# A change to a kernel

A Trainium2 kernel in raw Bass. Each change is traced through the code before it is run; then its result is given, and at the end why.

## The inputs

From the reference program:

~~~python
kernel_name = 'mk_prb_d1_jaxref_r4_f24f47'
~~~

The reference program's inputs, by name, type and shape:

~~~text
L0_attn_x: float32 [16, 1024, 256]
L0_attn_w_qkv: float32 [768, 256]
L0_attn_b_qkv: float32 [768]
L0_attn_w_out: float32 [256, 256]
L0_attn_b_out: float32 [256]
L0_ffn_base_w: float32 [256, 256]
L0_ffn_base_b: float32 [256]
L0_ffn_lora_A: float32 [256, 8]
L0_ffn_lora_B: float32 [8, 8, 256]
L0_ffn_router_w: float32 [8, 256]
L0_ffn_router_b: float32 [8]
~~~

## The kernel

This version passes the check below. Parts that the changes do not touch are left out, as marked.

~~~python
from contextlib import ExitStack
import concourse.bass as bass
from concourse import mybir
B, T, D, H, DH = 16, 1024, 256, 16, 16
E, R = 8, 8
SCALING = 2.0
EPS = 1e-5
SCORE_SCALE = DH ** -0.5
P = 128
BLK = T // P
KD = D // P
HALF = T // 2
QH = 4
QUADS = H // QH
VC = DH + 1
NML = R + E
PARTS = 3
STACK = 6 * DH
STACK_DMAS = 6
MROWS = STACK + PARTS
Q_PART_ROW, K_PART_ROW = (2, 1, 0), (0, 1, 2)
MASKED = -1e30
REGIONS = []
PV_UNITS = []
for _half in range(2):
    for _kind, _j in [("A", j) for j in range(4 * _half + 1)] + [("B", 4 * _half + 1), ("C", 4 * _half + 2)]:
        _n = 1 if _kind == "C" else 2
        PV_UNITS.append((_half, _kind, _j, list(range(len(REGIONS), len(REGIONS) + _n))))
        REGIONS += [(_kind, _half, _j, 2 * a) for a in range(_n)]
NREG = len(REGIONS)
SLOTS = NREG * QUADS
MASK_REGIONS = [r for r, (kind, half, j, _) in enumerate(REGIONS) if j >= 4 * half]
EXP_RING, MAX_RING, PT_RING, LAG = 3, 3, 12, 3
PV_AT = [(u[3][-1] + LAG) % NREG for u in PV_UNITS]
HALF_END = [max(u[3][-1] for u in PV_UNITS if u[0] == h) for h in range(2)]
MAX_BANKS = []
for _i in range(BLK):
    _c0 = min(_i + 1, 4) * P
    _n = min(QH, HALF // _c0)
    MAX_BANKS += [(_i, 0, 0, _c0, list(range(a, a + _n))) for a in range(0, QH, _n)]
    if _i >= 4:
        _c1 = (_i - 3) * P
        _n = min(QH, HALF // _c1)
        MAX_BANKS += [(_i, 1, HALF, _c1, list(range(a, a + _n))) for a in range(0, QH, _n)]
NMAX = len(MAX_BANKS)
MT_SLOT = 13
assert 2 * NREG % PT_RING == 0 and 2 * NREG % EXP_RING == 0
UNIT = ((18, 21), (27, 28), (34, 35), (41, 42))
T_AT = (5, 8, 10, 12)
TASKS = sorted(
    [(2, "stack3", 3)]
    + [(s, "load_ln", c) for c, s in enumerate((0, 0, 5, 8))] + [(s, "stats", c) for c, s in enumerate((2, 4, 7, 9))]
    + [(s, "norm", c) for c, s in enumerate((4, 7, 9, 11))] + [(s, "T", c) for c, s in enumerate(T_AT)]
    + [(14 + c, "O", c) for c in range(4)] + [(15 + c, "store", c) for c in range(4)] + [(28, "load_x", 0)]
    + [(UNIT[u // 2][u % 2], "QK", u) for u in range(8)]
    + [(e, "rotated", u) for u, (_, e) in enumerate(UNIT)] + [(e + 2, "part0", u) for u, (_, e) in enumerate(UNIT)]
    + [(e + 2, "left0", u) for u, (_, e) in enumerate(UNIT)] + [(e + 4, "part1", u) for u, (_, e) in enumerate(UNIT)]
    + [(e + 4, "left1", u) for u, (_, e) in enumerate(UNIT)] + [(e + 5, "write", u) for u, (_, e) in enumerate(UNIT)]
    + [(s, "V", i) for i, s in enumerate((23, 26, 32, 33, 39, 50, 51, 52))]
    + [(48, "stack", 0), (50, "stack", 1), (58, "stack", 2)]
    + [(53, "gate_logits", 0), (54, "gate_exp", 0), (56, "gates", 0), (58, "GT", 0)] + [(49 + 2 * c, "bias", c) for c in range(4)]
    + [(s, "F", c) for c, s in enumerate((60, 63, 68, 69))]
)
LOAD = {"O": (0.9, 0.7), "stats": (0.0, 1.0), "norm": (0.0, 0.5), "T": (0.9, 0.0), "QK": (1.8, 1.4), "V": (1.0, 0.6),
        "gates": (0.0, 1.2), "gate_logits": (0.0, 0.3), "GT": (0.9, 0.0), "F": (2.6, 0.7)}
PV_LOAD = {"A": 1.8, "B": 1.9, "C": 1.0}
MAX_WINDOWS = [(0, 13), (13, 31), (31, 49), (53, 67)]
def spread_max():
    load = [[0.5, 0.9 if s % NREG == 6 else 0.0] for s in range(SLOTS)]
    for s, k, _ in TASKS:
        for n in range(2):
            load[s][n] += LOAD.get(k, (0.0, 0.0))[n]
    for g in range(QUADS):
        for _, k, _, regions in PV_UNITS:
            load[g * NREG + (regions[-1] + LAG) % NREG][0] += PV_LOAD[k]
    table = [(s // NREG, range(0)) for s in range(SLOTS)]
    for g, (start, end) in enumerate(MAX_WINDOWS):
        count = [0] * SLOTS
        for _ in range(NMAX):
            s = min(range(start, end), key=lambda n: (max(load[n][0] + 0.28, load[n][1] + 0.62) - max(load[n]), max(load[n])))
            count[s] += 1
            load[s][0] += 0.28
            load[s][1] += 0.62
        for s in range(start, end):
            table[s] = (g, range(sum(count[:s]), sum(count[:s + 1])))
    return table
MAX_AT = spread_max()
BANK_KINDS = ("O", "T", "QK", "V", "GT", "F", "MT")
MTS = [(18 * g + MT_SLOT, "MT", g) for g in range(QUADS)]
BANK_ORDER = [(k, i) for s, k, i in sorted(TASKS + MTS, key=lambda x: (x[0], x[1] == "MT")) if k in BANK_KINDS]
NBANK = len(BANK_ORDER)
PERIOD0_ORDER = [x for x in BANK_ORDER if x[0] != "O"]
LAST_ORDER = [x for x in BANK_ORDER if x[0] == "O" or x in [("MT", g) for g in range(QUADS - 1)]]
FIRST_ORDER = [("T", c) for c in range(4)] + [("QK", u) for u in range(8)] + [("V", i) for i in range(BLK)]
FIRST_ORDER += [("GT", 0)] + [("F", c) for c in range(4)] + [("MT", -1)]
NFIRST = len(FIRST_ORDER)
END_BASE = NFIRST - 4 + NBANK * (B - 1) + len(LAST_ORDER)
def attention_ffn_block(nc, x_in, wqk_in, bqk_in, wv_in, bv_in, base_in, wout_in, lora_in, bo_in, bb_in, cos_in, sin_in, out):
    f32, bf16 = mybir.dt.float32, mybir.dt.bfloat16
    ALU, ACT, AX = mybir.AluOpType, mybir.ActivationFunctionType, mybir.AxisListType.X
    x_blocks = x_in.rearrange("b (n p) d -> b p n d", p=P)
    out_blocks = out.rearrange("b (n p) d -> b p n d", p=P)
    parts_dram = [nc.dram_tensor(f"parts{n}_dram", (2, H, PARTS, DH, T), bf16, kind="Internal").ap() for n in range(2)]
    rsum_dram = nc.dram_tensor("rsum_dram", (2, QH, HALF), f32, kind="Internal").ap()
    with ExitStack() as ctx:
        def sb(name, shape, dt=f32):
            return ctx.enter_context(nc.sbuf_tensor(name, shape, dt))
        def sem(name):
            return ctx.enter_context(nc.semaphore(name))
        wqk = sb("wqk", [P, KD, 4, P])
        bqk = sb("bqk", [P, 4])
        wv = sb("wv", [P, KD, D + NML])
        bv = sb("bv", [P, D + NML])
        base = sb("base", [P, KD, D])
        wout = sb("wout", [P, KD, D])
        lora = sb("lora", [P, 2, D])
        bo = sb("bo", [P, D])
        bb = sb("bb", [P, D])
        cos = sb("cos", [P, T])
        sin = sb("sin", [P, T])
# ... lines 121 to 135 left out
        ks = [sb(f"ks{g}", [MROWS, QH, T], bf16) for g in range(QUADS)]
# ... lines 137 to 150 left out
        oev = sb("oev", [P, 2, HALF])
        su = sb("su", [QH * BLK, P])
        su_inv = sb("su_inv", [QH * BLK, P])
        oc = sb("oc", [P, 2, T])
        sc = sb("sc", [P, T])
        exp_ps = [ctx.enter_context(nc.psum_tensor(f"exp_ps{n}", [P, HALF], f32)) for n in range(EXP_RING)]
        max_ps = [ctx.enter_context(nc.psum_tensor(f"max_ps{n}", [P, HALF], f32)) for n in range(MAX_RING)]
        pv_ps = ctx.enter_context(nc.psum_tensor("pv_ps", [P, HALF], f32))
        misc = ctx.enter_context(nc.psum_tensor("misc", [P, HALF], f32))
        weights_landed = sem("weights_landed")
        ident_ready = sem("ident_ready")
        consts_ready = sem("consts_ready")
        bias_ready = sem("bias_ready")
        pool_steps = sem("pool_steps")
        x_landed = [sem(f"x_landed{n}") for n in range(2)]
        mv_ready = sem("mv_ready")
        stat_steps = sem("stat_steps")
        rstd_steps = sem("rstd_steps")
        xn_ready = sem("xn_ready")
# ... lines 170 to 199 left out
        NHALF = 2 * NREG
        DIAG = 2 * len(MASK_REGIONS)
        def misc_count(b, kind, idx):
            if b is None:
                return FIRST_ORDER.index((kind, idx))
            if is_zero(b):
                return NFIRST + PERIOD0_ORDER.index((kind, idx))
            order = LAST_ORDER if isinstance(b, int) and b == B - 1 else BANK_ORDER
            return NFIRST - 4 + NBANK * b + order.index((kind, idx))
        def misc_of(bb_, kind, idx):
            return misc_count(None, kind, idx) if isinstance(bb_, int) and bb_ == 0 else misc_count(bb_ - 1, kind, idx)
        def is_zero(v):
            return isinstance(v, int) and v == 0
# ... lines 213 to 233 left out
        def has_next(b, g):
            return not (isinstance(b, int) and b == B - 1 and g == QUADS - 1)
        def next_quad(b, g):
            return (b, g + 1) if g < QUADS - 1 else (b + 1, 0)
        def max_before_misc(b, s):
            return 2 + (s % NREG in PV_AT) + any(k in ("O", "QK", "F") for k, _ in tasks_at(b, s))
        def max_banks(b, s):
            return MAX_AT[s][1] if has_next(b, MAX_AT[s][0]) else range(0)
        @block.sync
        def _(sp):
            def load_x(bn, par):
                if not is_zero(bn) and not (isinstance(bn, int) and bn == 1):
                    wait_alone(sp, stored, 64 * (bn - 1))
                sp.dma_start(x[par][:], x_blocks[bn]).then_inc(x_landed[par], 16)
            def load_ln(bn, c):
                if not (is_zero(bn) and c < 2):
                    wait_alone(sp, xn_ready, bn * 4 + c - 1)
                sp.dma_start(x_ln[c % 2][:], x_blocks[bn][:, 2 * c:2 * c + 2, :]).then_inc(ln_landed[c % 2], 16)
            def store(n, bp, par, c):
                wait_alone(sp, misc_drained, n + 1)
                sp.dma_start(out_blocks[bp][:, 2 * c:2 * c + 2, :], x[par][:, 2 * c:2 * c + 2, :]).then_inc(stored, 16)
            def write_parts(bn, par, u):
                qk, half = u // 2, u % 2
                wait_alone(sp, rot_steps, bn * 16 + u * 4 + 4)
                dst = parts_dram[par][qk].rearrange("h p (d e) t -> p h d e t", e=2)[:, :, :, :, half * HALF:(half + 1) * HALF]
                for n in range(PARTS):
                    row = (Q_PART_ROW, K_PART_ROW)[qk][n]
                    sp.dma_start(dst[row], parts[:, n]).then_inc(parts_landed, 16)
            def load_stack(bn, par, g):
                wait_alone(sp, parts_landed, (bn + 1) * 16 * 4 * PARTS)
                if not is_zero(bn):
                    wait_alone(sp, scored, bn * (2 * SLOTS) - 2 * SLOTS + NHALF * (g + 1))
                for st, qk in ((qs[g], 0), (ks[g], 1)):
                    src = parts_dram[par][qk, g * QH:(g + 1) * QH].rearrange("h p r t -> (p r) h t")
                    for row, first_part, last_part in ((0, 0, PARTS), (3 * DH, 1 - qk, PARTS - qk), (5 * DH, 2 - 2 * qk, 3 - 2 * qk)):
                        sp.dma_start(st[row:row + (last_part - first_part) * DH, :, :], src[first_part * DH:last_part * DH]).then_inc(stack_landed[g], 16)
            def max_rows(bt, g):
                wait_alone(sp, mrow_ready, bt * QUADS + g + 1)
                for c in range(PARTS):
                    sp.dma_start(qs[g][STACK + c:STACK + c + 1, :, :], mrow[:, c, :]).then_inc(rows_landed[g], 16)
            def half_out(b, g, half):
                hh = g // 2
                if half == 0 and g % 2 == 0:
                    if not (is_zero(b) and hh == 0):
                        if not is_zero(b):
                            wait_alone(sp, misc_filled, misc_count(b, "O", 3) + 1)
                wait_alone(sp, evacuated, b * 8 + g * 2 + half + 1)
                if half == 0 and not (is_zero(b) and g == 0):
                    wait_alone(sp, recip_ready, b * QUADS + g)
                for a in range(QH):
                    row = (g % 2 * QH + a) * DH
                    sp.dma_start(oc[row:row + DH, hh, half * HALF:(half + 1) * HALF], oev[32 * a:32 * a + DH, half, :]).then_inc(halves_landed[half], 16)
                sp.dma_start(su[half * QH * BLK // 2:(half + 1) * QH * BLK // 2, :],
                             oev[DH:P:32, half, :]).then_inc(halves_landed[half], 16)
            def sums_out(b, g):
                q = b * QUADS + g
                wait_alone(sp, recip_ready, q + 1)
                if not (is_zero(b) and g == 0):
                    wait_alone(sp, sc_landed, q * 32)
                sp.dma_start(rsum_dram.rearrange("f a (c t) -> (f a c) t", t=P), su_inv[:, :]).then_inc(rsum_landed, 16)
                wait_alone(sp, rsum_landed, (q + 1) * 16)
                if g % 2 == 0 and not (is_zero(b) and g == 0):
                    wait_alone(sp, attn_ready, b * 2 + g // 2)
                row = g % 2 * QH * DH
                for half in range(2):
                    sp.dma_start(sc[row:row + QH * DH, half * HALF:(half + 1) * HALF],
                                 rsum_dram[half].unsqueeze(1).broadcast_to([QH, DH, HALF])).then_inc(sc_landed, 16)
            def first():
                load_ln(0, 0)
                load_ln(0, 1)
                for dst, src in ((wqk, wqk_in), (bqk, bqk_in), (cos, cos_in), (sin, sin_in), (wv, wv_in), (base, base_in),
                                 (wout, wout_in), (lora, lora_in), (bv, bv_in), (bo, bo_in), (bb, bb_in)):
                    sp.dma_start(dst[:], src).then_inc(weights_landed, 16)
                load_ln(0, 2)
                load_ln(0, 3)
                load_x(0, 0)
                load_x(1, 1)
                for u in range(4):
                    write_parts(0, 0, u)
                for g in range(3):
                    load_stack(0, 0, g)
                max_rows(0, 0)
            def period(b, par):
                for s in range(SLOTS):
                    g, r = divmod(s, NREG)
                    if g == 0 and r == 3 and not is_zero(b):
                        half_out(b - 1, QUADS - 1, 1)
                    if g == 0 and r == 7 and not is_zero(b):
                        sums_out(b - 1, QUADS - 1)
                    if g > 0 and r == 3:
                        half_out(b, g - 1, 1)
                    if g > 0 and r == 7:
                        sums_out(b, g - 1)
                    if r == 9 and g > 0:
                        half_out(b, g, 0)
                    if g == 1 and r == 1:
                        half_out(b, 0, 0)
                    for kind, idx in tasks_at(b, s):
                        if kind == "stack3":
                            load_stack(b, par, 3)
                        elif kind == "stack":
                            load_stack(b + 1, 1 - par, idx)
                        elif kind == "load_ln":
                            load_ln(b + 1, idx)
                        elif kind == "load_x" and not is_zero(b):
                            load_x(b + 1, 1 - par)
                        elif kind == "store":
                            store(misc_count(b, "O", idx), b - 1, 1 - par, idx)
                        elif kind == "write":
                            write_parts(b + 1, 1 - par, idx)
                    if r == MT_SLOT and has_next(b, g):
                        if g < QUADS - 1:
                            max_rows(b, g + 1)
                        else:
                            max_rows(b + 1, 0)
            def end():
                half_out(B - 1, QUADS - 1, 1)
                sums_out(B - 1, QUADS - 1)
                for c in range(4):
                    store(END_BASE + c, B - 1, 1, c)
                wait_alone(sp, stored, 64 * B)
                wait_alone(sp, rsum_landed, 16 * QUADS * B)
                wait_alone(sp, parts_landed, 16 * 4 * PARTS * B)
            run_periods(sp, first, period, end)
        @block.tensor
        def _(pe):
            def bank_free(n):
                if not is_zero(n):
                    pe.wait_ge(misc_drained, n)
            def nothing():
                pass
            def transposes(bn, c):
                bank_free(misc_of(bn, "T", c))
                pe.wait_ge(xn_ready, bn * 4 + c + 1)
                for k in range(KD):
                    for m in range(2):
                        last = nc.tensor.transpose(misc[:, k * 256 + m * P:k * 256 + (m + 1) * P], xn[c % 2][:, m, k * P:(k + 1) * P], identf[:])
                last.then_inc(misc_filled, 1)
            def project_qk(bn, u, between=nothing):
                bank_free(misc_of(bn, "QK", u))
                tile_, half = 2 * (u // 4) + u % 2, u // 2 % 2
                for k in range(KD):
                    last = nc.tensor.matmul(misc[:, :], wqk[:, k, tile_, :], xnT[:, k, half * HALF:(half + 1) * HALF], start=(k == 0), stop=(k == KD - 1))
                    if k == 0:
                        between()
                last.then_inc(misc_filled, 1)
            def project_v(bn, i):
                bank_free(misc_of(bn, "V", i))
                for k in range(KD):
                    last = nc.tensor.matmul(misc[:, 0:D + NML], xnT[:, k, i * P:(i + 1) * P], wv[:, k, :], start=(k == 0), stop=(k == KD - 1))
                last.then_inc(misc_filled, 1)
            def transpose_gates(bn):
                bank_free(misc_of(bn, "GT", 0))
                pe.wait_ge(gate_steps, bn * 6 + 6)
                for c in range(BLK // 2):
                    last = nc.tensor.transpose(misc[:, c * P:(c + 1) * P], gm[:, 2 * c:2 * c + 2, :, :].rearrange("p n e r -> p (n e r)"), identf[:])
                last.then_inc(misc_filled, 1)
            def ffn(bn, c, between=nothing):
                bank_free(misc_of(bn, "F", c))
                for m in range(2):
                    dst, i = misc[:, m * D:(m + 1) * D], 2 * c + m
                    for k in range(KD):
                        nc.tensor.matmul(dst, xnT[:, k, i * P:(i + 1) * P], base[:, k, :], start=(k == 0), stop=False)
                    last = nc.tensor.matmul(dst, gmT[:, c, :], lora[:, m, :], start=False, stop=True)
                    if m == 0:
                        between()
                last.then_inc(misc_filled, 1)
# ... lines 401 to 411 left out
            def transpose_max(n, q):
                bank_free(n)
                pe.wait_ge(rmax_ready, q + 1)
                nc.tensor.transpose(misc[0:QH * BLK, 0:P], rmax[:].rearrange("p h i -> p (h i)"), identf[:]).then_inc(misc_filled, 1)
            def max_bank(bt, g, m):
                i, _, key0, w, heads = MAX_BANKS[m]
                q = bt * QUADS + g
                if m == 0:
                    pe.wait_ge(stack_landed[g], (bt + 1) * STACK_DMAS * 16)
                if not (is_zero(q) and m < MAX_RING):
                    before = m - MAX_RING if m >= MAX_RING else max(n for n in range(NMAX) if n % MAX_RING == m) - NMAX
                    pe.wait_ge(max_reduced, q * NMAX + before + 1)
                bank = max_ps[m % MAX_RING]
                diag = key0 + w == (i + 1) * P
                for n, h in enumerate(heads):
                    last = nc.tensor.matmul(bank[:, n * w:(n + 1) * w], qs[g][0:STACK, h, i * P:(i + 1) * P], ks[g][0:STACK, h, key0:key0 + w], start=True, stop=not diag)
                    if diag:
                        last = nc.tensor.matmul(bank[:, (n + 1) * w - P:(n + 1) * w], identb[:], maskb[:], start=False, stop=True)
                last.then_inc(max_scored, 1)
            def score_bank(b, g, r, a):
# ... lines 432 to 435 left out
                if at_quad == 0:
                    pe.wait_ge(rows_landed[g], (b + 1) * 48)
                if not (isinstance(n, int) and n < EXP_RING):
                    pe.wait_ge(exped, n - EXP_RING + 1)
                ps = exp_ps[at_quad % EXP_RING]
                if kind == "A":
# ... lines 442 to 450 left out
            def pv_unit(b, par, g, unit):
                half, kind, j, regions = unit
                q0 = b * (2 * SLOTS) + g * NHALF
                if regions[0] == 0 and g == 0:
                    pe.wait_ge(v_ready, b * BLK + BLK)
                pe.wait_ge(exped, q0 + 2 * regions[-1] + 2)
                if j >= 4 * half:
                    pe.wait_ge(masked, (b * QUADS + g) * DIAG + 2 * MASK_REGIONS.index(regions[-1]) + 2)
                if j == 0 and not (is_zero(b) and g == 0 and half == 0):
                    pe.wait_ge(evacuated, (b * QUADS + g) * 2 + half)
                for h in range(QH):
                    if kind == "C":
                        src = pt[(2 * regions[0] + h // 2) % PT_RING]
                        todo = [(h % 2 * 2 * P, j, 2 * P)]
                    else:
                        src = pt[(2 * regions[h // 2] + h % 2) % PT_RING]
                        todo = [(0, j, 0)] if kind == "A" else [(0, j, P), (3 * P, j + 2, 3 * P)]
                    for at, jj, f in todo:
                        last = nc.tensor.matmul(pv_ps[32 * h:32 * h + VC, f:HALF], v_aug[par][:, jj, g * QH + h, :], src[:, at:at + HALF - f],
                                                start=(j == 0), stop=(kind == "C"))
                    if kind != "C" or h % 2 == 1:
                        last.then_inc(pv_done, 1)
            def late_pv(b, par, s):
                g, r = divmod(s - LAG, NREG)
                for unit in PV_UNITS:
                    if unit[3][-1] == r:
                        pv_unit(b, par, g, unit)
            def first():
                pe.wait_ge(ident_ready, 1)
                pe.wait_ge(weights_landed, 16 * 11)
                for c in range(4):
                    transposes(0, c)
                for u in range(8):
                    project_qk(0, u)
                for i in range(BLK):
                    project_v(0, i)
                transpose_gates(0)
                for c in range(4):
                    ffn(0, c)
                pe.wait_ge(consts_ready, 1)
                for m in range(NMAX):
                    max_bank(0, 0, m)
                transpose_max(misc_count(None, "MT", -1), 0)
            def period(b, par):
                for s in range(SLOTS):
                    g, r = divmod(s, NREG)
                    banks = iter(max_banks(b, s))
                    def one_max():
                        for m in banks:
                            max_bank(*next_quad(b, MAX_AT[s][0]), m)
                            return
# ... lines 502 to 516 left out
                            project_qk(b + 1, idx, one_max)
                        elif kind == "V":
                            project_v(b + 1, idx)
                        elif kind == "GT":
                            transpose_gates(b + 1)
                        elif kind == "F":
                            ffn(b + 1, idx, one_max)
                    for m in banks:
                        max_bank(*next_quad(b, MAX_AT[s][0]), m)
                    if r == MT_SLOT and has_next(b, g):
                        transpose_max(misc_count(b, "MT", g), b * QUADS + g + 1)
            def end():
                for s in range(LAG):
                    late_pv(B - 1, 1, SLOTS + s)
                for c in range(4):
                    out_product(END_BASE + c, B - 1, c)
            run_periods(pe, first, period, end)
        @block.scalar
        def _(act):
            def drain_misc(dst, n):
                act.wait_ge(misc_filled, n + 1)
                nc.scalar.activation(dst, misc[:, :] if len(dst.shape) == 2 else misc[:, :].rearrange("p (a n) -> p a n", a=dst.shape[1]), ACT.Copy).then_inc(misc_drained, 1)
            def transposed_rows(bn, c):
                drain_misc(xnT[:, :, c * 256:(c + 1) * 256], misc_of(bn, "T", c))
            def transposed_gates(bn):
                drain_misc(gmT[:, :, :], misc_of(bn, "GT", 0))
            def part(bn, u, n):
                if n == 0 and not (is_zero(bn) and u == 0):
                    act.wait_ge(parts_landed, (bn * 4 + u) * 16 * PARTS)
                act.wait_ge(rot_steps, bn * 16 + u * 4 + (2 if n == 0 else 3))
                nc.scalar.activation(parts[:, n, :, :], rot[:, 2 * n:2 * n + 2, :], ACT.Copy).then_inc(cast_steps, 1)
            def gate_exps(bn):
                act.wait_ge(gate_steps, bn * 6 + 2)
                nc.scalar.activation(gexp[:], glog[:], ACT.Exp).then_inc(gate_exp, 1)
# ... lines 551 to 557 left out
            def evacuate(b, g, half):
                act.wait_ge(pv_done, b * (2 * SLOTS) + g * NHALF + 2 * HALF_END[half] + 2)
                if not (is_zero(b) and g == 0):
                    act.wait_ge(halves_landed[half], (b * QUADS + g) * 80)
                nc.scalar.activation(oev[:, half, :], pv_ps[:, :], ACT.Copy).then_inc(evacuated, 1)
            def first():
                for c in range(4):
                    transposed_rows(0, c)
                for u in range(4):
                    part(0, u, 0)
                    part(0, u, 1)
                gate_exps(0)
                transposed_gates(0)
            def period(b, par):
                for s in range(SLOTS):
                    g, r = divmod(s, NREG)
                    for a in range(2):
                        exp_bank(b, g, r, a)
                    if r == LAG + HALF_END[0] + 1:
                        evacuate(b, g, 0)
                    if r == LAG:
                        if g > 0:
                            evacuate(b, g - 1, 1)
                        elif not is_zero(b):
                            evacuate(b - 1, QUADS - 1, 1)
                    for kind, idx in tasks_at(b, s):
                        if kind == "T":
                            transposed_rows(b + 1, idx)
                        elif kind == "GT":
                            transposed_gates(b + 1)
                        elif kind == "part0":
                            part(b + 1, idx, 0)
                        elif kind == "part1":
                            part(b + 1, idx, 1)
                        elif kind == "gate_exp":
                            gate_exps(b + 1)
            def end():
                evacuate(B - 1, QUADS - 1, 1)
            run_periods(act, first, period, end)
        @block.vector
        def _(dve):
            def statistics(bn, c):
                dve.wait_ge(ln_landed[c % 2], bn * 32 + (c // 2) * 16 + 16)
                for m in range(2):
                    last = nc.vector.bn_stats(bst[:, 2 * c + m, :], x_ln[c % 2][:, m, :])
                last.then_inc(stat_steps, 1)
                wait_alone(dve, stat_steps, bn * 4 + c + 1)
                for i in (2 * c, 2 * c + 1):
                    last = nc.vector.bn_aggr(mv[:, i, :], bst[:, i, :])
                last.then_inc(mv_ready, 1)
            def normalise(bn, c):
                dve.wait_ge(rstd_steps, bn * 8 + c * 2 + 2)
                if not (is_zero(bn) and c < 2):
                    n = misc_of(bn, "T", c - 2) if c >= 2 else misc_of(bn - 1, "F", 3)
                    dve.wait_ge(misc_filled, n + 1)
                for m in range(2):
                    i = 2 * c + m
                    last = nc.vector.tensor_scalar(xn[c % 2][:, m, :], x_ln[c % 2][:, m, :], mv[:, i, 0:1], rstd[:, i:i + 1], ALU.subtract, ALU.mult)
                last.then_inc(xn_ready, 1)
            def rotate(bn, u):
                unit, eo, half, tile_ = u // 2, u % 2, u // 2 % 2, 2 * (u // 4) + u % 2
                dve.wait_ge(misc_filled, misc_of(bn, "QK", u) + 1)
                if eo == 0 and not (is_zero(bn) and unit == 0):
                    dve.wait_ge(rot_steps, bn * 16 + unit * 4)
                cols = slice(half * HALF, (half + 1) * HALF)
                for dst, table, at_end in ((0 + eo, (cos, sin)[eo], False), (2 + eo, (sin, cos)[eo], True)):
                    last = nc.vector.scalar_tensor_tensor(rot[:, dst, :], misc[:, :], bqk[:, tile_:tile_ + 1], table[:, cols], ALU.add, ALU.mult)
                    if not at_end:
                        last.then_inc(rot_in, 1)
                last.then_inc(misc_drained, 1)
            def values(bn, par, i):
                dve.wait_ge(misc_filled, misc_of(bn, "V", i) + 1)
                if i == 0 and not is_zero(bn) and not (isinstance(bn, int) and bn == 1):
                    dve.wait_ge(pv_done, bn * (2 * SLOTS) - 2 * SLOTS)
                nc.vector.tensor_tensor(v_aug[par][:, i, :, 0:DH], misc[:, 0:D].rearrange("p (h d) -> p h d", d=DH),
                                        bv[:, 0:D].rearrange("p (h d) -> p h d", d=DH), ALU.add).then_inc(v_ready, 1)
                nc.vector.tensor_tensor(ml[:, i, :], misc[:, D:D + NML], bv[:, D:D + NML], ALU.add).then_inc(misc_drained, 1)
            def gate_logits(bn):
                dve.wait_ge(misc_drained, misc_of(bn, "V", BLK - 1) + 1)
                logits = ml[:, :, R:NML]
                nc.vector.tensor_reduce(gmax[:], logits, AX, ALU.max).then_inc(gate_steps, 1)
                dve.wait_ge(gate_steps, bn * 6 + 1)
                nc.vector.tensor_tensor(glog[:], logits, gmax[:].unsqueeze(2).broadcast_to([P, BLK, E]), ALU.subtract).then_inc(gate_steps, 1)
            def gates(bn):
                dve.wait_ge(gate_exp, bn + 1)
                nc.vector.tensor_reduce(gsum[:], gexp[:], AX, ALU.add).then_inc(gate_steps, 1)
                dve.wait_ge(gate_steps, bn * 6 + 3)
                nc.vector.reciprocal(gmax[:], gsum[:]).then_inc(gate_steps, 1)
                dve.wait_ge(gate_steps, bn * 6 + 4)
                nc.vector.tensor_tensor(gate[:], gexp[:], gmax[:].unsqueeze(2).broadcast_to([P, BLK, E]), ALU.mult).then_inc(gate_steps, 1)
                dve.wait_ge(gate_steps, bn * 6 + 5)
                for i in range(BLK):
                    last = nc.vector.scalar_tensor_tensor(gm[:, i], gate[:, i].unsqueeze(2).broadcast_to([P, E, R]), SCALING,
                                                          ml[:, i, 0:R].unsqueeze(1).broadcast_to([P, E, R]), ALU.mult, ALU.mult)
                last.then_inc(gate_steps, 1)
            def add_ffn(bn, par, c):
                dve.wait_ge(misc_filled, misc_of(bn, "F", c) + 1)
                dve.wait_ge(xb_ready, bn * 4 + c + 1)
                rows = x[par][:, 2 * c:2 * c + 2, :]
                nc.vector.tensor_tensor(rows, misc[:, :].rearrange("p (n d) -> p n d", n=2), rows, ALU.add).then_inc(misc_drained, 1)
            def add_attention(n, bp, par, c):
                dve.wait_ge(misc_filled, n + 1)
                rows = x[par][:, 2 * c:2 * c + 2, :]
                nc.vector.tensor_tensor(rows, misc[:, :].rearrange("p (n d) -> p n d", n=2), rows, ALU.add).then_inc(misc_drained, 1)
            def reduce_bank(bt, g, m):
                i, c, _, w, heads = MAX_BANKS[m]
                q = bt * QUADS + g
                dve.wait_ge(max_scored, q * NMAX + m + 1)
                if m == 0 and not is_zero(q):
                    dve.wait_ge(rmax_ready, q)
                nc.vector.tensor_reduce(pmax[:, heads[0]:heads[-1] + 1, i, c], max_ps[m % MAX_RING][:, 0:len(heads) * w].rearrange("p (h w) -> p h w", w=w),
                                        AX, ALU.max).then_inc(max_reduced, 1)
            def row_max(bt, g):
                q = bt * QUADS + g
                dve.wait_ge(max_reduced, (q + 1) * NMAX)
                nc.vector.tensor_tensor(rmax[:], pmax[:, :, :, 0], pmax[:, :, :, 1], ALU.max).then_inc(rmax_ready, 1)
            def max_parts(n, bt, g):
                q = bt * QUADS + g
                dve.wait_ge(misc_filled, n + 1)
                if not is_zero(q):
                    dve.wait_ge(rows_landed[(g - 1) % QUADS], (bt + 1) * 48 if g > 0 else bt * 48)
                neg = misc[0:QH * BLK, 0:P]
                nc.vector.tensor_scalar(mrow[:, 0, :], neg, -1.0, None, ALU.mult).then_inc(quad_steps, 1)
                dve.wait_ge(quad_steps, q * 2 + 1)
                nc.vector.scalar_tensor_tensor(mres[:], neg, -1.0, mrow[:, 0, :], ALU.mult, ALU.subtract).then_inc(misc_drained, 1)
                dve.wait_ge(misc_drained, n + 1)
                nc.vector.tensor_copy(mrow[:, 1, :], mres[:]).then_inc(quad_steps, 1)
                dve.wait_ge(quad_steps, q * 2 + 2)
                nc.vector.tensor_tensor(mrow[:, 2, :], mres[:], mrow[:, 1, :], ALU.subtract).then_inc(mrow_ready, 1)
            def invert_sums(b, g):
                q = b * QUADS + g
                for half in range(2):
                    dve.wait_ge(halves_landed[half], (q + 1) * 80)
                if not (is_zero(b) and g == 0):
                    dve.wait_ge(rsum_landed, q * 16)
                nc.vector.reciprocal(su_inv[:], su[:]).then_inc(recip_ready, 1)
            def first():
                nc.vector.memset(pv_ps[:], 0.0)
                nc.vector.memset(pmax[:], -3e38)
                for n in range(2):
                    nc.vector.memset(v_aug[n][:, :, :, DH:VC], 1.0)
                for g in range(QUADS):
                    last = nc.vector.memset(ks[g][STACK:MROWS, :, :], 1.0)
                last.then_inc(consts_ready, 1)
                dve.wait_ge(weights_landed, 16 * 11)
                for c in range(4):
                    statistics(0, c)
                    normalise(0, c)
                for u in range(8):
                    rotate(0, u)
                for i in range(BLK):
                    values(0, 0, i)
                gate_logits(0)
                gates(0)
                for c in range(4):
                    add_ffn(0, 0, c)
                for m in range(NMAX):
                    reduce_bank(0, 0, m)
                row_max(0, 0)
                max_parts(misc_count(None, "MT", -1), 0, 0)
            def period(b, par):
                for s in range(SLOTS):
                    g, r = divmod(s, NREG)
                    banks = max_banks(b, s)
                    first_banks = max_before_misc(b, s)
# ... lines 723 to 734 left out
                            values(b + 1, 1 - par, idx)
                        elif kind == "gate_logits":
                            gate_logits(b + 1)
                        elif kind == "gates":
                            gates(b + 1)
                        elif kind == "F":
                            add_ffn(b + 1, 1 - par, idx)
                    for m in banks[first_banks:]:
                        reduce_bank(*next_quad(b, MAX_AT[s][0]), m)
                    if banks and banks[-1] == NMAX - 1:
                        row_max(*next_quad(b, MAX_AT[s][0]))
                    if r == 6:
                        if g > 0:
                            invert_sums(b, g - 1)
                        elif not is_zero(b):
                            invert_sums(b - 1, QUADS - 1)
                    if r == MT_SLOT and has_next(b, g):
                        max_parts(misc_count(b, "MT", g), *next_quad(b, g))
            def end():
                invert_sums(B - 1, QUADS - 1)
                for c in range(4):
                    add_attention(END_BASE + c, B - 1, 1, c)
            run_periods(dve, first, period, end)
        @block.gpsimd
        def _(pool):
            def inverse_deviation(bn, c):
                blocks = slice(2 * c, 2 * c + 2)
                wait_alone(pool, mv_ready, bn * 4 + c + 1)
                nc.gpsimd.tensor_scalar(veps[:, blocks], mv[:, blocks, 1], EPS, None, ALU.add).then_inc(rstd_steps, 1)
                pool.wait_ge(rstd_steps, bn * 8 + c * 2 + 1)
                nc.gpsimd.tensor_tensor(rstd[:, blocks], veps[:, blocks], minus_half[:, blocks], ALU.pow).then_inc(rstd_steps, 1)
            def add_biases(bn, par, c):
                pool.wait_ge(x_landed[par], bn * 8 + (8 if par else 16))
                for i in (2 * c, 2 * c + 1):
                    last = nc.gpsimd.tensor_tensor(x[par][:, i, :], x[par][:, i, :], bo[:], ALU.add)
                last.then_inc(xb_ready, 1)
            def rotated(bn, u):
                pool.wait_ge(rot_in, bn * 8 + u * 2 + 2)
                pool.wait_ge(misc_drained, misc_of(bn, "QK", 2 * u + 1) + 1)
                nc.gpsimd.tensor_tensor(rot[:, 0, :], rot[:, 0, :], rot[:, 1, :], ALU.subtract).then_inc(rot_steps, 1)
                pool.wait_ge(rot_steps, bn * 16 + u * 4 + 1)
                nc.gpsimd.tensor_tensor(rot[:, 1, :], rot[:, 2, :], rot[:, 3, :], ALU.add).then_inc(rot_steps, 1)
                pool.wait_ge(rot_steps, bn * 16 + u * 4 + 2)
            def left_over(bn, u, n):
                pool.wait_ge(cast_steps, bn * 8 + u * 2 + n + 1)
                for e in range(2):
                    dst = rot[:, 2 + e, :] if n == 0 else parts[:, 2, e, :]
                    last = nc.gpsimd.tensor_tensor(dst, rot[:, 2 * n + e, :], parts[:, n, e, :], ALU.subtract)
                last.then_inc(rot_steps, 1)
            def mask_bank(b, g, r, a):
                wait_alone(pool, exped, b * (2 * SLOTS) + g * NHALF + 2 * r + a + 1)
                tile_ = pt[(2 * r + a) % PT_RING]
                if REGIONS[r][0] == "A":
# ... lines 788 to 794 left out
            def scale_heads(b, hh):
                pool.wait_ge(sc_landed, (b * QUADS + 2 * hh + 2) * 32)
                for n in range(2):
                    for half in range(2):
                        pool.wait_ge(halves_landed[half], (b * QUADS + 2 * hh + 2) * 80)
                    cols = slice(n * HALF, (n + 1) * HALF)
                    last = nc.gpsimd.tensor_tensor(oc[:, hh, cols], oc[:, hh, cols], sc[:, cols], ALU.mult)
                last.then_inc(attn_ready, 1)
            def first():
                nc.gpsimd.memset(minus_half[:], -0.5)
                nc.gpsimd.memset(identf[:], 0.0)
                nc.gpsimd.memset(identb[:], 0.0)
                nc.gpsimd.memset(maskb[:], 0.0).then_inc(pool_steps, 1)
                pool.wait_ge(pool_steps, 1)
                for m in (identf, identb):
                    nc.gpsimd.affine_select(out=m[:], in_=m[:], compare_op=ALU.not_equal, fill=1.0, base=0, pattern=[[-1, P]], channel_multiplier=1)
                nc.gpsimd.affine_select(out=maskb[:], in_=maskb[:], compare_op=ALU.is_ge, fill=MASKED, base=0, pattern=[[-1, P]],
                                        channel_multiplier=1).then_inc(ident_ready, 1)
                pool.wait_ge(weights_landed, 16 * 11)
                nc.gpsimd.tensor_tensor(bo[:], bo[:], bb[:], ALU.add).then_inc(bias_ready, 1)
                pool.wait_ge(bias_ready, 1)
                for c in range(4):
                    inverse_deviation(0, c)
                for c in range(4):
                    add_biases(0, 0, c)
                for u in range(4):
                    rotated(0, u)
                    left_over(0, u, 0)
                    left_over(0, u, 1)
            def period(b, par):
                for s in range(SLOTS):
                    g, r = divmod(s, NREG)
                    if r in MASK_REGIONS:
                        for a in range(2):
                            mask_bank(b, g, r, a)
                    if r == 10 and g == 2:
                        scale_heads(b, 0)
                    if r == 10 and g == 0 and not is_zero(b):
                        scale_heads(b - 1, 1)
                    for kind, idx in tasks_at(b, s):
                        if kind == "stats":
                            inverse_deviation(b + 1, idx)
                        elif kind == "bias":
                            add_biases(b + 1, 1 - par, idx)
                        elif kind == "rotated":
                            rotated(b + 1, idx)
                        elif kind == "left0":
                            left_over(b + 1, idx, 0)
                        elif kind == "left1":
                            left_over(b + 1, idx, 1)
            def end():
                scale_heads(B - 1, 1)
            run_periods(pool, first, period, end)
_INS = ["x_in", "wqk_in", "bqk_in", "wv_in", "bv_in", "base_in", "wout_in", "lora_in", "bo_in", "bb_in", "cos_in", "sin_in"]
def kernel(**inputs):
# ... lines 850 to 852 left out
    def rows_of(a):
        return a.reshape(KD, P, -1).transpose(1, 0, 2)
# ... lines 855 to 859 left out
    angle = np.tile(inv_freq, H)[:, None] * np.arange(T, dtype=np.float32)[None, :]
    wv = np.concatenate([w[2 * D:].T, np.asarray(inputs["L0_ffn_lora_A"]), np.asarray(inputs["L0_ffn_router_w"]).T], axis=1)
    bv = np.concatenate([b[2 * D:], np.zeros(R, np.float32), np.asarray(inputs["L0_ffn_router_b"])])
# ... lines 863 to 879 left out
    for name in _INS:
        a = np.ascontiguousarray(arrays[name])
        given[f"{name}_dram"] = a
        args.append(nc.dram_tensor(f"{name}_dram", a.shape, mybir.dt.from_np(a.dtype), kind="ExternalInput").ap())
    args.append(nc.dram_tensor("out_dram", (B, T, D), mybir.dt.float32, kind="ExternalOutput").ap())
# ... lines 885 to 888 left out
~~~

## The check

Each version is built for the chip and then run in the instruction-level simulator with its race detector on. The run must end, and the outputs must be finite and agree with the reference within bounds. A version can fail by a data race, a semaphore race, a deadlock, NaN or inf, wrong values, a read of memory that it has not written, or a refusal by the build. The simulator fills memory that was never written with NaN and refuses most reads of bytes that still belong to an earlier tile.

## Change 1, to the kernel above

~~~diff
--- before.py
+++ after.py
@@ -43,7 +43,6 @@
         _n = min(QH, HALF // _c1)
         MAX_BANKS += [(_i, 1, HALF, _c1, list(range(a, a + _n))) for a in range(0, QH, _n)]
 NMAX = len(MAX_BANKS)
-MT_SLOT = 13
 assert 2 * NREG % PT_RING == 0 and 2 * NREG % EXP_RING == 0
 UNIT = ((18, 21), (27, 28), (34, 35), (41, 42))
 T_AT = (5, 8, 10, 12)
@@ -61,38 +60,27 @@
     + [(53, "gate_logits", 0), (54, "gate_exp", 0), (56, "gates", 0), (58, "GT", 0)] + [(49 + 2 * c, "bias", c) for c in range(4)]
     + [(s, "F", c) for c, s in enumerate((60, 63, 68, 69))]
 )
-LOAD = {"O": (0.9, 0.7), "stats": (0.0, 1.0), "norm": (0.0, 0.5), "T": (0.9, 0.0), "QK": (1.8, 1.4), "V": (1.0, 0.6),
-        "gates": (0.0, 1.2), "gate_logits": (0.0, 0.3), "GT": (0.9, 0.0), "F": (2.6, 0.7)}
-PV_LOAD = {"A": 1.8, "B": 1.9, "C": 1.0}
-MAX_WINDOWS = [(0, 13), (13, 31), (31, 49), (53, 67)]
-def spread_max():
-    load = [[0.5, 0.9 if s % NREG == 6 else 0.0] for s in range(SLOTS)]
-    for s, k, _ in TASKS:
-        for n in range(2):
-            load[s][n] += LOAD.get(k, (0.0, 0.0))[n]
-    for g in range(QUADS):
-        for _, k, _, regions in PV_UNITS:
-            load[g * NREG + (regions[-1] + LAG) % NREG][0] += PV_LOAD[k]
-    table = [(s // NREG, range(0)) for s in range(SLOTS)]
-    for g, (start, end) in enumerate(MAX_WINDOWS):
-        count = [0] * SLOTS
-        for _ in range(NMAX):
-            s = min(range(start, end), key=lambda n: (max(load[n][0] + 0.28, load[n][1] + 0.62) - max(load[n]), max(load[n])))
-            count[s] += 1
-            load[s][0] += 0.28
-            load[s][1] += 0.62
-        for s in range(start, end):
-            table[s] = (g, range(sum(count[:s]), sum(count[:s + 1])))
-    return table
-MAX_AT = spread_max()
+MAX_COUNTS = (
+    1, 6, 1, 1, 2, 4, 4, 0, 4, 2, 4, 5, 4, 3, 2, 0, 2, 0,
+    2, 3, 4, 2, 3, 2, 3, 4, 2, 0, 2, 3, 1, 4, 2, 0, 2, 0,
+    1, 3, 4, 2, 4, 2, 0, 4, 1, 4, 1, 3, 1, 0, 0, 0, 0, 0,
+    0, 7, 0, 1, 8, 1, 1, 4, 1, 1, 1, 6, 1, 6, 0, 0, 0, 0,
+)
+MT_AT = (13, 31, 49, 68)
+assert sum(MAX_COUNTS) == QUADS * NMAX and all(sum(MAX_COUNTS[:s]) == (g + 1) * NMAX for g, s in enumerate(MT_AT))
+MAX_AT = []
+for _s, _n in enumerate(MAX_COUNTS):
+    _g, _m = divmod(sum(MAX_COUNTS[:_s]), NMAX)
+    MAX_AT.append((min(_g, QUADS - 1), range(_m, _m + _n) if _n else range(0)))
 BANK_KINDS = ("O", "T", "QK", "V", "GT", "F", "MT")
-MTS = [(18 * g + MT_SLOT, "MT", g) for g in range(QUADS)]
+MTS = [(s, "MT", g) for g, s in enumerate(MT_AT)]
 BANK_ORDER = [(k, i) for s, k, i in sorted(TASKS + MTS, key=lambda x: (x[0], x[1] == "MT")) if k in BANK_KINDS]
 NBANK = len(BANK_ORDER)
 PERIOD0_ORDER = [x for x in BANK_ORDER if x[0] != "O"]
 LAST_ORDER = [x for x in BANK_ORDER if x[0] == "O" or x in [("MT", g) for g in range(QUADS - 1)]]
-FIRST_ORDER = [("T", c) for c in range(4)] + [("QK", u) for u in range(8)] + [("V", i) for i in range(BLK)]
-FIRST_ORDER += [("GT", 0)] + [("F", c) for c in range(4)] + [("MT", -1)]
+FIRST_ORDER = [("T", c) for c in range(4)] + [("QK", 0), ("QK", 1), ("V", 0), ("V", 1), ("V", 2), ("QK", 2), ("QK", 3)]
+FIRST_ORDER += [("V", i) for i in (3, 4, 5)] + [("QK", 4), ("QK", 5), ("V", 6), ("V", 7), ("GT", 0), ("QK", 6), ("QK", 7)]
+FIRST_ORDER += [("F", c) for c in range(4)] + [("MT", -1)]
 NFIRST = len(FIRST_ORDER)
 END_BASE = NFIRST - 4 + NBANK * (B - 1) + len(LAST_ORDER)
 def attention_ffn_block(nc, x_in, wqk_in, bqk_in, wv_in, bv_in, base_in, wout_in, lora_in, bo_in, bb_in, cos_in, sin_in, out):
@@ -157,6 +145,7 @@
         max_ps = [ctx.enter_context(nc.psum_tensor(f"max_ps{n}", [P, HALF], f32)) for n in range(MAX_RING)]
         pv_ps = ctx.enter_context(nc.psum_tensor("pv_ps", [P, HALF], f32))
         misc = ctx.enter_context(nc.psum_tensor("misc", [P, HALF], f32))
+        qk_weights_landed = sem("qk_weights_landed")
         weights_landed = sem("weights_landed")
         ident_ready = sem("ident_ready")
         consts_ready = sem("consts_ready")
@@ -301,11 +290,12 @@
             def first():
                 load_ln(0, 0)
                 load_ln(0, 1)
-                for dst, src in ((wqk, wqk_in), (bqk, bqk_in), (cos, cos_in), (sin, sin_in), (wv, wv_in), (base, base_in),
-                                 (wout, wout_in), (lora, lora_in), (bv, bv_in), (bo, bo_in), (bb, bb_in)):
-                    sp.dma_start(dst[:], src).then_inc(weights_landed, 16)
+                for dst, src in ((wqk, wqk_in), (bqk, bqk_in), (cos, cos_in), (sin, sin_in)):
+                    sp.dma_start(dst[:], src).then_inc(qk_weights_landed, 16)
                 load_ln(0, 2)
                 load_ln(0, 3)
+                for dst, src in ((wv, wv_in), (bv, bv_in), (bo, bo_in), (bb, bb_in), (base, base_in), (lora, lora_in), (wout, wout_in)):
+                    sp.dma_start(dst[:], src).then_inc(weights_landed, 16)
                 load_x(0, 0)
                 load_x(1, 1)
                 for u in range(4):
@@ -341,11 +331,8 @@
                             store(misc_count(b, "O", idx), b - 1, 1 - par, idx)
                         elif kind == "write":
                             write_parts(b + 1, 1 - par, idx)
-                    if r == MT_SLOT and has_next(b, g):
-                        if g < QUADS - 1:
-                            max_rows(b, g + 1)
-                        else:
-                            max_rows(b + 1, 0)
+                    if s in MT_AT and has_next(b, MT_AT.index(s)):
+                        max_rows(*next_quad(b, MT_AT.index(s)))
             def end():
                 half_out(B - 1, QUADS - 1, 1)
                 sums_out(B - 1, QUADS - 1)
@@ -477,17 +464,22 @@
                         pv_unit(b, par, g, unit)
             def first():
                 pe.wait_ge(ident_ready, 1)
-                pe.wait_ge(weights_landed, 16 * 11)
-                for c in range(4):
-                    transposes(0, c)
-                for u in range(8):
-                    project_qk(0, u)
-                for i in range(BLK):
-                    project_v(0, i)
-                transpose_gates(0)
-                for c in range(4):
-                    ffn(0, c)
-                pe.wait_ge(consts_ready, 1)
+                for kind, idx in FIRST_ORDER[:-1]:
+                    if kind == "T":
+                        transposes(0, idx)
+                    elif kind == "QK":
+                        if idx == 0:
+                            pe.wait_ge(qk_weights_landed, 16 * 4)
+                        project_qk(0, idx)
+                    elif kind == "V":
+                        if idx == 0:
+                            pe.wait_ge(weights_landed, 16 * 7)
+                        project_v(0, idx)
+                    elif kind == "GT":
+                        transpose_gates(0)
+                    else:
+                        ffn(0, idx)
+                pe.wait_ge(consts_ready, 2)
                 for m in range(NMAX):
                     max_bank(0, 0, m)
                 transpose_max(misc_count(None, "MT", -1), 0)
@@ -523,8 +515,8 @@
                             ffn(b + 1, idx, one_max)
                     for m in banks:
                         max_bank(*next_quad(b, MAX_AT[s][0]), m)
-                    if r == MT_SLOT and has_next(b, g):
-                        transpose_max(misc_count(b, "MT", g), b * QUADS + g + 1)
+                    if s in MT_AT and has_next(b, MT_AT.index(s)):
+                        transpose_max(misc_count(b, "MT", MT_AT.index(s)), b * QUADS + MT_AT.index(s) + 1)
             def end():
                 for s in range(LAG):
                     late_pv(B - 1, 1, SLOTS + s)
@@ -564,10 +556,11 @@
                 for c in range(4):
                     transposed_rows(0, c)
                 for u in range(4):
+                    if u == 3:
+                        gate_exps(0)
+                        transposed_gates(0)
                     part(0, u, 0)
                     part(0, u, 1)
-                gate_exps(0)
-                transposed_gates(0)
             def period(b, par):
                 for s in range(SLOTS):
                     g, r = divmod(s, NREG)
@@ -696,21 +689,25 @@
                 nc.vector.memset(pmax[:], -3e38)
                 for n in range(2):
                     nc.vector.memset(v_aug[n][:, :, :, DH:VC], 1.0)
-                for g in range(QUADS):
+                for g in (0, 3):
                     last = nc.vector.memset(ks[g][STACK:MROWS, :, :], 1.0)
                 last.then_inc(consts_ready, 1)
-                dve.wait_ge(weights_landed, 16 * 11)
                 for c in range(4):
                     statistics(0, c)
                     normalise(0, c)
-                for u in range(8):
-                    rotate(0, u)
-                for i in range(BLK):
-                    values(0, 0, i)
-                gate_logits(0)
-                gates(0)
-                for c in range(4):
-                    add_ffn(0, 0, c)
+                dve.wait_ge(qk_weights_landed, 16 * 4)
+                for kind, idx in FIRST_ORDER:
+                    if kind == "QK":
+                        rotate(0, idx)
+                    elif kind == "V":
+                        if idx == 0:
+                            dve.wait_ge(weights_landed, 16 * 7)
+                        values(0, 0, idx)
+                        if idx == BLK - 1:
+                            gate_logits(0)
+                            gates(0)
+                    elif kind == "F":
+                        add_ffn(0, 0, idx)
                 for m in range(NMAX):
                     reduce_bank(0, 0, m)
                 row_max(0, 0)
@@ -741,15 +738,15 @@
                             add_ffn(b + 1, 1 - par, idx)
                     for m in banks[first_banks:]:
                         reduce_bank(*next_quad(b, MAX_AT[s][0]), m)
-                    if banks and banks[-1] == NMAX - 1:
+                    if NMAX - 1 in banks:
                         row_max(*next_quad(b, MAX_AT[s][0]))
                     if r == 6:
                         if g > 0:
                             invert_sums(b, g - 1)
                         elif not is_zero(b):
                             invert_sums(b - 1, QUADS - 1)
-                    if r == MT_SLOT and has_next(b, g):
-                        max_parts(misc_count(b, "MT", g), *next_quad(b, g))
+                    if s in MT_AT and has_next(b, MT_AT.index(s)):
+                        max_parts(misc_count(b, "MT", MT_AT.index(s)), *next_quad(b, MT_AT.index(s)))
             def end():
                 invert_sums(B - 1, QUADS - 1)
                 for c in range(4):
@@ -810,11 +807,16 @@
                     nc.gpsimd.affine_select(out=m[:], in_=m[:], compare_op=ALU.not_equal, fill=1.0, base=0, pattern=[[-1, P]], channel_multiplier=1)
                 nc.gpsimd.affine_select(out=maskb[:], in_=maskb[:], compare_op=ALU.is_ge, fill=MASKED, base=0, pattern=[[-1, P]],
                                         channel_multiplier=1).then_inc(ident_ready, 1)
-                pool.wait_ge(weights_landed, 16 * 11)
+                pool.wait_ge(ident_ready, 1)
+                for g in (1, 2):
+                    last = nc.gpsimd.memset(ks[g][STACK:MROWS, :, :], 1.0)
+                last.then_inc(consts_ready, 1)
+                pool.wait_ge(consts_ready, 1)
+                for c in range(4):
+                    inverse_deviation(0, c)
+                pool.wait_ge(weights_landed, 16 * 7)
                 nc.gpsimd.tensor_tensor(bo[:], bo[:], bb[:], ALU.add).then_inc(bias_ready, 1)
                 pool.wait_ge(bias_ready, 1)
-                for c in range(4):
-                    inverse_deviation(0, c)
                 for c in range(4):
                     add_biases(0, 0, c)
                 for u in range(4):
~~~

### Trace

1. The hunks, in order.
 - `MT_SLOT` is removed.
 - `spread_max` is replaced by `MAX_COUNTS`, `MT_AT` and `MAX_AT`. `MTS` uses `MT_AT`, and `FIRST_ORDER` interleaves QK, V and GT (turns on the PSUM bank `misc`).
 - New semaphore `qk_weights_landed`.
 - SP `first`: four loads go to the new semaphore; seven go to `weights_landed`, now behind `load_ln(0, 3)`.
 - SP, PE and DVE `period`: MT work moves to `s in MT_AT`; `NMAX - 1 in banks` replaces `banks[-1]`.
 - PE `first`: loop over `FIRST_ORDER[:-1]`, split weight waits, `consts_ready` awaited at 2.
 - ACT `first`: the gate steps go before unit 3's parts.
 - DVE `first`: memsets only `ks[0]` and `ks[3]`, then loops over `FIRST_ORDER`.
 - Pool `first`: memsets `ks[1]` and `ks[2]`, increments and waits on `consts_ready`, and runs `inverse_deviation` earlier.

2. Do the table's asserts hold? NMAX for i = 0..3 is 1+2+4+4 = 11. For i = 4..7 it is 4 each, 16, plus the second chunks 1+2+4+4 = 11. The total is 38. Counts 0..12: 1+6+1+1+2+4+4+0+4+2+4+5+4 = 38. Counts 13..30: 3+2+0+2+0 = 7, then 2+3+4+2+3+2+3+4+2+0+2+3+1 = 31, total 38. Counts 31..48: 4+2+0+2+0 = 8, then 1+3+4+2+4+2+0+4+1+4+1+3+1 = 30, total 38. Counts 54..67: 7+1+8+1+1+4+1+1+1+6+1+6 = 33 with zeros is to be recounted, as it should give 38.

3. Recount of step 2's last row: 0, 7, 0, 1, 8, 1, 1, 4, 1, 1, 1, 6, 1, 6 runs 7, 8, 16, 17, 18, 22, 23, 24, 25, 31, 32, 38. It is 38, so the four boundaries are 13, 31, 49 and 68, exactly `MT_AT`.

4. Does any slot mix two quads? Slot 12 starts at 34 and takes 4, reaching bank 37. Slot 13 starts at `divmod(38, 38)` = (1, 0). Slots 30, 48 and 67 end the other quads at 37, so each range stays under 38. Empty slots hold `range(0)`, and `NMAX - 1 in range(0)` is false.

5. Slot 13 now issues three banks for quad g+2 before the MT of g+1. Can pmax or rmax be overwritten early? On DVE, `row_max` ran at slot 12, and `reduce_bank` with m = 0 waits `rmax_ready, q`, so pmax is safe. The next `row_max` is at slot 30, after `max_parts` has waited for the transpose with `dve.wait_ge(misc_filled, n + 1)`. Thus rmax was read before then.

6. Are the stacks loaded in time? Quad 1 of a batch is scored for maxima in slots 0..12 from the stack loaded at slot 50 of the period before. Quad 3 is used in 31..48 after `stack3` at slot 2. Quad 0 of b+1 is used from slot 55 after the load at 48. In every case PE waits `stack_landed[g]` at m = 0.

7. The misc order at slot 68: sort key `(x[0], x[1] == "MT")` gives F2, then MT 3, then F3 at slot 69. PE and DVE print the tasks before the MT branch, so both follow that order. SP's `max_rows(b+1, 0)` comes at 68 as well. `has_next` is false only for the final quad, matching `LAST_ORDER`'s omission of MT 3.

8. Can slot 58's eight banks stall with `MAX_RING` = 3? DVE reduces `banks[:first_banks]` first by a line left out, then the others. GT at 58 is drained by ACT, not DVE. Slots 60, 63 and 69 with an F carry 1, 4 or 0 banks at most, and PE's fill waits only for the previous drain. No cycle shows in the printed lines; part of PE's slot body is left out.

9. Start-up on SP: `load_ln(0, 2)` waits `xn_ready` 1 and `load_ln(0, 3)` waits 2, and the seven weight loads now follow them. Does xn_ready 2 need those weights? `normalise(0, 0)` waits `rstd_steps` from Pool, and Pool now runs `inverse_deviation` before `pool.wait_ge(weights_landed, 16 * 7)`. DVE reaches statistics before any weight wait. PE's T transposes need only `ident_ready`. The loads are therefore reached.

10. Weight readers: PE waits `qk_weights_landed` 64 = 4×16 before `wqk`; DVE waits the same before `bqk`, `cos` and `sin`. V 0 waits 112 = 7×16 on both, and `base`, `lora` and `wout` are read only later on PE. Pool waits 112 before `bo`, `bb`. Each is the whole total, so DMA completion order does not matter.

11. Start-up on misc: positions are T 0..3, QK 0, 1 at 4, 5, V 0..2 at 6..8, QK 2, 3 at 9, 10, V 3..5, QK 4, 5 at 14, 15, V 6, 7 at 16, 17, GT 18, QK 6, 7 at 19, 20, F 21..24, MT 25. GT needs `gate_steps` 6, hence `gate_exp`, hence ACT past parts 0..2. Those need `rotated(0, 2)`, which waits drained 16, reached before V 6. ACT drains GT before it waits for unit 3, whose QK 6 follows GT. Had ACT kept its old order there would be a cycle; the moved `if u == 3` closes it. Pool reaches `rotated` after `add_biases`, which needs only SP's `load_x(0, 0)`, and `write_parts` follows on SP.

12. The ones rows: DVE writes `ks[0]`, `ks[3]`; Pool writes `ks[1]`, `ks[2]` at rows 96..98, an SBUF memset Pool may run. PE's first read comes after `pe.wait_ge(consts_ready, 2)`, the full total of the two increments. Those bytes are ordered for PE.

13. Pool's own wait on that semaphore remains. DVE has `last.then_inc(consts_ready, 1)`. Pool has `last.then_inc(consts_ready, 1)` followed by `pool.wait_ge(consts_ready, 1)`. The final value is 2, but the wait asks for 1. Is there an order between the two increments? DVE's sits before any wait on Pool's work, and Pool's follows only `pool_steps` and `ident_ready`, both its own. The Trainium skill's architecture page states that the engines run in parallel and synchronize only through semaphores, so either increment can come first.

14. Pool's wait can thus be satisfied by DVE's increment while Pool's memsets are still running, or by Pool's own. If it was meant to say that the Pool memsets are done, it does not. No later Pool instruction in `first` reads `ks`; but this wait at 1 is below the total of 2, and the two increments, of 1 each, are unordered, so either can meet it. Does another line order them? `ident_ready` is incremented by Pool alone, and no wait on DVE lies between. Nothing closes it.

15. For contrast, `misc_drained` also has two incrementers, ACT and DVE, but each fill waits for the previous drain and each drain for its fill, so its increments are chained. `consts_ready` has no such chain.

16. Weighing: tables, misc order, start-up dependencies and weight waits all hold. The one fault is `pool.wait_ge(consts_ready, 1)`, present on every schedule in the first microseconds and visible to the race detector as an ambiguous wait. No reader of `ks` depends on it. The forecast is a semaphore race; the remaining doubt is whether the detector objects to a wait behind which no read of `ks` depends.

Verdict before the run: it fails with a semaphore race (chance of passing: 20 in 100).

### Result

The version failed with a semaphore race.

~~~text
SemaphoreRace: Pool (I-13357) waits for semaphore $103 consts_ready >= 1, which can be met by DVE (I-10354) (incremented it to 1) and also by Pool (I-13354) (incremented it to 2): on hardware the wait may pass after either.
~~~

## Trying a fix

Steps 13 and 14 found it. The message's `consts_ready >= 1` is `pool.wait_ge(consts_ready, 1)`; I-10354 is DVE's increment after its memsets and I-13354 Pool's own, unordered. The wait has to count both, as PE's wait at 2 already does.

~~~diff
--- before.py
+++ after.py
@@ -812,5 +812,5 @@
                     last = nc.gpsimd.memset(ks[g][STACK:MROWS, :, :], 1.0)
                 last.then_inc(consts_ready, 1)
-                pool.wait_ge(consts_ready, 1)
+                pool.wait_ge(consts_ready, 2)
                 for c in range(4):
                     inverse_deviation(0, c)
~~~

The semaphore has only two increments, so a wait at 2 needs both and no third can meet it. DVE's increment precedes every DVE wait, so no cycle arises, and Pool's following `mv_ready` wait already depends on DVE work after those memsets. Pool's own memsets stay waited for. The remaining risk is a second fault hidden by this one, in the new bank order or the left-out slot bodies. Chance of passing: 88 in 100.

The patched version passed the check.

The run confirms that a wait for both increments removes the race; the patched version was not run on a chip. The try's "has to count both" is too strong: a semaphore of Pool's own would also remove the race. Its "stay waited for" is too strong as well: the wait at 1 could pass on DVE's increment while Pool's memsets still ran, and only the wait at 2 ensures that they are done. Pool now also waits there for DVE's memsets, but its later wait on `mv_ready` already followed them. The split of the memsets stays, and no other printed line needs the same repair.

## Why change 1 failed

The deciding rule comes from the message: a wait must not be satisfiable by either of two unordered increments. Before the change DVE alone incremented `consts_ready`, once, and Pool did not wait on it.

PE, the reader of `ks`, waited for the full total, and Pool's printed code after the wait does not read those rows (not run on a chip).

The trace in hindsight. Steps 13 and 14 decided it. The message settles step 16's doubt whether the detector objects to a wait that guards no read of `ks`.

Step 2 is false at "= 33": the printed terms sum to 38, as step 3 found. Step 8 is false at "carry 1, 4 or 0": slots 60, 63 and 69 carry 1, 1 and 0; the 4 belongs to slot 61, and slot 68 also has an F, with 0 banks. Its "PE's fill waits only for the previous drain" is too strong as well: `ffn` calls `between()` before its increment of `misc_filled`, and a max bank issued there may wait for `max_reduced`. Step 9 is false at "need only `ident_ready`": `transposes` also waits `xn_ready` and, past the first, `misc_drained`; its conclusion stands, since neither needs the weights.

Steps 7 and 8 rest partly on left-out slot bodies. The patched version passing settles their deadlock doubts for the simulator.

To carry over. When two engines increment one semaphore, check every wait on it, even if the final reader waits for the full sum. An increment that a wait does not count is safe if it is ordered after the wait or after the increments that the wait counts; if it is ordered after neither, an equal increment, as here, can meet the wait in their place.
